# A change to a kernel

A Trainium2 kernel in Tile. Each change is traced through the code before it is run; then its result is given, and at the end why.

## The inputs

From the reference program:

~~~python
kernel_name = 'mk_prb_d2_jaxref_r8_9703f1'
~~~

The reference program's inputs, by name, type and shape:

~~~text
L0_attn_x: float32 [4, 256, 512]
L0_attn_Wq_d: float32 [512, 12]
L0_attn_bq_d: float32 [12]
L0_attn_W_qk: float32 [12, 128]
L0_attn_b_qk: float32 [128]
L0_attn_Wkv_d: float32 [512, 4]
L0_attn_bkv_d: float32 [4]
L0_attn_Wv_u: float32 [4, 512]
L0_attn_bv_u: float32 [512]
L0_attn_Wo: float32 [512, 512]
L0_attn_bo: float32 [512]
L0_ffn_W_gate: float16 [1792, 512]
L0_ffn_W_up: float16 [1792, 512]
L0_ffn_W_down: float16 [512, 1792]
L1_attn_in_proj_w: float32 [512, 2048]
L1_attn_conv_w: float32 [1024, 4]
L1_attn_conv_b: float32 [1024]
L1_attn_x_proj_w: float32 [64, 1024]
L1_attn_dt_proj_w: float32 [1024, 32]
L1_attn_dt_bias: float32 [1024]
L1_attn_A_log: float32 [1024, 16]
L1_attn_D_param: float32 [1024]
L1_attn_out_proj_w: float32 [512, 1024]
L1_attn_dt_ln_w: float32 [32]
L1_attn_B_ln_w: float32 [16]
L1_attn_C_ln_w: float32 [16]
L1_ffn_base_W: float32 [512, 512]
L1_ffn_router_W: float32 [8, 512]
L1_ffn_lora_A: float32 [8, 512, 16]
L1_ffn_lora_B: float32 [8, 16, 512]
~~~

## The kernel

This version passes the check below.

~~~python
from contextlib import ExitStack
import concourse.bass as bass
import concourse.tile as tile
from concourse import mybir
from concourse._compat import with_exitstack
F16 = mybir.dt.float16
F32 = mybir.dt.float32
F32R = mybir.dt.float32r
AF = mybir.ActivationFunctionType
ALU = mybir.AluOpType
AX = mybir.AxisListType
PSUM = bass.MemoryType.PSUM
DRAM = bass.MemoryType.DRAM
P = 128
B, S, D = 4, 256, 512
T = B * S
NTB = T // P
HC = D // P
NH, KVL, QL = 32, 4, 12
M = 1792
MC = M // P
DIN, NST, KC, RK = 1024, 16, 4, 32
DC = DIN // P
NE, LR = 8, 16
NG = 4
NB = P // NG
LN_EPS = 1e-5
RMS_EPS = 1e-6
C_ID, C_REP, C_MK, C_MQ, C_REV, C_BLK, C_END = 0, 128, 256, 260, 264, 280, 344
V_CW, V_CB, V_DB, V_AL, V_D, V_END = 0, 4, 5, 6, 22, 23
@with_exitstack
def block_kernel(
    ctx: ExitStack,
    tc: tile.TileContext,
    x_d: bass.AP,
    cst_d: bass.AP,
    wlat_d: bass.AP,
    wqk_d: bass.AP,
    blat_d: bass.AP,
    wvt_d: bass.AP,
    wo_d: bass.AP,
    bo_d: bass.AP,
    wgu_d: bass.AP,
    wd_d: bass.AP,
    inx_d: bass.AP,
    inz_d: bass.AP,
    vec_d: bass.AP,
    xp_d: bass.AP,
    dtw_d: bass.AP,
    lnw_d: bass.AP,
    ow_d: bass.AP,
    base_d: bass.AP,
    rl_d: bass.AP,
    lb_d: bass.AP,
    out_d: bass.AP,
):
    nc = tc.nc
    mm = nc.tensor.matmul
    ctx.enter_context(tc.manual_schedule())
    keep = ctx.enter_context(tc.tile_pool(name="keep", bufs=1))
    x = keep.tile([P, NTB, D], F32, name="x")
    cst = keep.tile([P, C_END], F32, name="cst")
    def load_block(tb, eng):
        eng.dma_start(x[:, tb, :], x_d[tb * P : (tb + 1) * P, :])
    load_block(0, nc.scalar)
    nc.sync.dma_start(cst, cst_d)
    load_block(1, nc.scalar)
    load_block(2, nc.sync)
    load_block(3, nc.sync)
    ident = cst[:, C_ID : C_ID + P]
    rep = cst[:, C_REP : C_REP + P]
    eps = keep.tile([P, 3], F32, name="eps")
    nc.vector.memset(eps[:, 0:1], LN_EPS)
    nc.vector.memset(eps[:, 1:2], RMS_EPS)
    nc.vector.memset(eps[:, 2:3], -1.0)
    l0 = ctx.enter_context(ExitStack())
    psmm = ctx.enter_context(tc.tile_pool(name="psmm", bufs=3, space=PSUM))
    ps0 = ExitStack()
    pssc = ps0.enter_context(tc.tile_pool(name="pssc", bufs=2, space=PSUM))
    psav = ps0.enter_context(tc.tile_pool(name="psav", bufs=1, space=PSUM))
    att = ExitStack()
    ap1 = att.enter_context(tc.tile_pool(name="att", bufs=1, side="right"))
    wlat = ap1.tile([P, HC, QL + P], F32, name="wlat")
    nc.sync.dma_start(wlat, wlat_d)
    wqk = ap1.tile([QL, 1 + 2 * P], F32, name="wqk")
    nc.sync.dma_start(wqk, wqk_d)
    blat = ap1.tile([P, 3], F32, name="blat")
    nc.sync.dma_start(blat, blat_d)
    mat = l0.enter_context(tc.tile_pool(name="mat", bufs=1))
    m_att = mat.tile([P, 2, D], F32, name="m_att")
    live = {}
    fold = ExitStack()
    make = fold.enter_context(tc.tile_pool(name="fold", bufs=1))
    bo = mat.tile([1, D + P], F32, name="bo")
    idh = ident.rearrange("p (g h r) -> p g h r", g=4, h=4)
    zq = make.tile([P, 4, 4 + P], F32, name="zq")
    nc.gpsimd.memset(zq, 0.0)
    zs = make.tile([40, 4, P], F32, name="zs")
    nc.gpsimd.memset(zs, 0.0)
    zz = make.tile([40, S], F32, name="zz")
    nc.gpsimd.memset(zz, 0.0)
    selq = ap1.tile([P, 4, 4 + P], F32R, name="selq")
    selk = ap1.tile([40, 4, P], F32R, name="selk")
    ks = ap1.tile([40, S], F32R, name="ks")
    mask = ap1.tile([P, 8], F32, name="mask")
    zk = ap1.tile([P, NTB, 56], F32, name="zk")
    nc.gpsimd.memset(zk, 0.0)
    mpl2 = []
    for i in range(2):
        t = ap1.tile([P, 2, 4, 32], F32, name=f"mpl{i}")
        nc.gpsimd.memset(t, 0.0)
        mpl2.append(t)
    def selections():
        zh = zq[:, :, 4:].rearrange("p g (h r) -> p g h r", h=4)
        for r in (0, 8):
            nc.gpsimd.tensor_copy(zh[:, :, :, r : r + 4], idh[:, :, :, 0:4])
        nc.gpsimd.tensor_copy(selq, zq)
        for h4 in range(4):
            for k in range(2):
                nc.gpsimd.tensor_copy(
                    zs[32 * k : 32 * k + 8, h4, 32 * h4 + 8 * k : 32 * h4 + 8 * k + 8].rearrange(
                        "p (a r) -> p a r", a=2
                    ),
                    ident[32 * k : 32 * k + 8, 32 * k : 32 * k + 4].unsqueeze(1)
                    .to_broadcast([8, 2, 4]),
                )
            nc.gpsimd.tensor_copy(
                zs[0:8, h4, 32 * h4 + 16 : 32 * h4 + 24], ident[0:8, 4:5].to_broadcast([8, 8])
            )
        nc.gpsimd.tensor_copy(selk, zs)
        nc.gpsimd.tensor_copy(ks, zz)
    def masks():
        nc.vector.tensor_reduce(
            mask, ident.rearrange("p (h r) -> p r h", h=4)[:, 16:24, :], AX.X, ALU.add
        )
        nc.vector.tensor_scalar_mul(mask, mask, -1.0)
    def fold_load():
        live["wvt"] = ffn.tile([P, 4, P], F32, tag="g", name="wvt", bufs=2)
        nc.sync.dma_start(live["wvt"], wvt_d)
        live["wo"] = ap1.tile([P, 4, D], F32, tag="pe", name="wo", bufs=2)
        nc.sync.dma_start(live["wo"], wo_d)
        nc.sync.dma_start(bo, bo_d)
    def fold_att(hf):
        wvt, wo = live["wvt"], live["wo"]
        pm = psmm.tile([P, D], F32, tag="mm", name="pm")
        for c in range(2):
            mm(pm, lhsT=wvt[:, 2 * hf + c, :], rhs=wo[:, 2 * hf + c, :],
               start=(c == 0), stop=(c == 1 and hf == 1))
        if hf == 0:
            mm(pm, lhsT=bo[:, D : D + P], rhs=bo[:, 0:D], start=False, stop=True)
        nc.scalar.copy(m_att[:, hf, :], pm)
    tok = {}
    def ln_begin(th):
        tok[th] = (
            ap1.tile([P, HC, 512], F32, tag="pe", name="xnT", bufs=2),
            tuple(ffn.tile([P, HC, 512], F32R, tag=f"x{n}", name=f"x{n}") for n in ("hi", "lo")),
            ap1.tile([P, 4, 2], F32, tag="ln_mv", name="mv"),
            ap1.tile([P, 4], F32, tag="ln_rs", name="rs"),
        )
    def ln_stats(th, i):
        mv = tok[th][2]
        st = ap1.tile([P, 6], F32, tag="ln_st", name="st", bufs=2)
        nc.vector.bn_stats(st, x[:, 4 * th + i, :])
        nc.vector.bn_aggr(mv[:, i, :], st)
    def ln_root(th, i, n):
        mv, rs = tok[th][2:]
        nc.scalar.activation(rs[:, i : i + n], mv[:, i : i + n, 1], AF.Sqrt, bias=eps[:, 0:1])
    def ln_scale(th, i, n):
        mv, rs = tok[th][2:]
        nc.vector.reciprocal(rs[:, i : i + n], rs[:, i : i + n])
        for k in range(i, i + n):
            xn = ap1.tile([P, D], F32, tag="ln_xn", name="xn", bufs=2)
            nc.vector.tensor_scalar(
                xn, x[:, 4 * th + k, :], mv[:, k, 0:1], rs[:, k : k + 1], ALU.subtract, ALU.mult
            )
            tok[th, k] = xn
    def ln_turn(th, i):
        xnT, (hi, lo) = tok[th][:2]
        pt = psmm.tile([P, HC, P], F32, tag="mm", name="pt")
        for hc in range(HC):
            nc.tensor.transpose(pt[:, hc, :], tok[th, i][:, hc * P : (hc + 1) * P], ident)
        w = slice(i * P, (i + 1) * P)
        nc.scalar.copy(hi[:, :, w], pt)
        nc.scalar.copy(xnT[:, :, w], pt)
        tok[th, i] = pt
    def ln_rest(th, i):
        hi, lo = tok[th][1]
        w = slice(i * P, (i + 1) * P)
        nc.vector.tensor_tensor(lo[:, :, w], tok[th, i], hi[:, :, w].bitcast(F32), ALU.subtract)
    qs, kms = {}, {}
    def latents(b):
        xnT = tok[b // 2][0][:, :, b % 2 * S : (b % 2 + 1) * S]
        pl = psmm.tile([P, 2, S], F32, tag="mm", name="pl")
        for hc in range(HC):
            mm(pl[:8, 0, :], lhsT=wlat[:, hc, QL : QL + 8], rhs=xnT[:, hc, :],
               start=(hc == 0), stop=(hc == HC - 1))
        kT = ap1.tile([8, S], F32, tag="kT", name="kT")
        nc.scalar.activation(kT, pl[:8, 0, :], AF.Identity, bias=blat[0:8, 2:3])
        nc.scalar.copy(ks[0:8, :], kT)
        nc.vector.tensor_tensor(ks[32:40, :], kT, ks[0:8, :].bitcast(F32), ALU.subtract)
        yield
        pc = psmm.tile([P, 2, S], F32, tag="mm", name="pc")
        for hc in range(HC):
            mm(pc[:QL, 0, :], lhsT=wlat[:, hc, 0:QL], rhs=xnT[:, hc, :],
               start=(hc == 0), stop=(hc == HC - 1))
        cq = ap1.tile([P, 512], F32, tag="rd", name="cq")[:QL, 0:S]
        nc.scalar.activation(cq, pc[:QL, 0, :], AF.Identity, bias=wqk[:, 0:1])
        yield
        km = ap1.tile([P, 4, S], F32R, tag="km", name="km", bufs=2)
        for h in range(2):
            p = psmm.tile([P, 2, S], F32, tag="mm", name="pkm")
            for i in range(2):
                mm(p[:, i, :], lhsT=selk[:, 2 * h + i, :], rhs=ks, start=True, stop=True)
            (nc.scalar.copy if h else nc.vector.tensor_copy)(km[:, 2 * h : 2 * h + 2, :], p)
        kms[b] = km
        yield
        pq = psmm.tile([P, 2, S], F32, tag="mm", name="pq")
        q8 = ap1.tile([P, 2, S], F32, tag="q8", name="q8")
        for hf in range(2):
            mm(pq[:, hf, :], lhsT=wqk[:, 1 + hf * P : 1 + (hf + 1) * P], rhs=cq,
               start=True, stop=True)
        for hf in range(2):
            nc.vector.tensor_scalar(
                q8[:, hf, :], pq[:, hf, :], blat[:, hf : hf + 1], 1.0 / KVL**0.5,
                ALU.add, ALU.mult,
            )
        part = [ap1.tile([P, 2, S], F32R, tag=f"q{n}", name=f"q{n}") for n in ("hi", "lo")]
        nc.scalar.copy(part[0], q8)
        nc.vector.tensor_tensor(part[1], q8, part[0].bitcast(F32), ALU.subtract)
        yield
        pz = psmm.tile([P, 2, 8], F32, tag="mm", name="pz")
        for i in range(2):
            nc.tensor.transpose(pz[:, i, :], kT[:, i * P : (i + 1) * P], ident[0:8, 0:8])
        nc.vector.tensor_copy(zk[:, 2 * b : 2 * b + 2, 24:32], pz)
        yield
        qg = ap1.tile([P, 4, 2, S], F32R, tag="qg", name="qg", bufs=2)
        qs[b] = qg
        for gq in range(4):
            p = psmm.tile([P, 2, S], F32, tag="mm", name="pqg")
            for hf in range(2):
                for k in range(2):
                    mm(p[:, hf, :], lhsT=selq[:, gq, 4 - 4 * k : 4 - 4 * k + P],
                       rhs=part[k][:, hf, :], start=(k == 0), stop=(k == 1))
            (nc.scalar.copy if gq % 2 else nc.vector.tensor_copy)(qg[:, gq], p)
            yield
    def scores_max(b, j):
        gq, hf, qb = j // 4, j // 2 % 2, j % 2
        sc = pssc.tile([P, 2, 512], F32, tag="sc", name="sc")
        for hp in range(2):
            mm(sc[:, hp, :], lhsT=qs[b][:, gq, hf, qb * P : (qb + 1) * P],
               rhs=kms[b][:, 2 * hp : 2 * hp + 2, :], start=True, stop=True)
        nc.vector.tensor_reduce(
            mpl2[b % 2][:, qb, :, 16 + 2 * gq + hf].rearrange("p (a i) -> p a i", a=2),
            sc.rearrange("p a (i k) -> p a i k", i=2), AX.X, ALU.max,
        )
    def put_max(b):
        pm = psmm.tile([P, S], F32, tag="mm", name="pmT")
        for qb in range(2):
            nc.tensor.transpose(
                pm[:, qb * P : (qb + 1) * P], mpl2[b % 2][:, qb].rearrange("p h r -> p (h r)"),
                ident,
            )
        for gq in range(4):
            for hf in range(2):
                g = 2 * gq + hf
                q = qs[b][:, gq, hf, :]
                nc.vector.scalar_tensor_tensor(
                    q, pm, mask[:, g : g + 1], q.bitcast(F32), ALU.mult, ALU.add
                )
    avs, pes = {}, {}
    def attend(b, k, t):
        c, h4 = k // 4, k % 4
        if t == 0:
            pes[b, k] = ap1.tile([P, 4, 512], F32, tag="pe", name="pe", bufs=2)
        sc = pssc.tile([P, 2, 512], F32, tag="sc", name="scT")
        for j in range(2):
            mm(sc[:, j, :], lhsT=kms[b][:, h4, c * P : (c + 1) * P], rhs=qs[b][:, 2 * t + j],
               start=True, stop=True)
        nc.scalar.activation(pes[b, k][:, 2 * t : 2 * t + 2, :], sc, AF.Exp)
    def weigh(b, k):
        c, h4 = k // 4, k % 4
        if k == 0:
            avs[b] = psav.tile([P, 2, S], F32, tag="av", name="av")
        for gq in range(4):
            mm(avs[b][32 * gq : 32 * gq + 32].rearrange("p a b -> p (a b)"),
               lhsT=zk[:, 2 * b + c, 24 - 8 * h4 : 56 - 8 * h4], rhs=pes[b, k][:, gq, :],
               start=(c == 0 and h4 == 0), stop=(c == 1 and h4 == 3))
    def normalize(b, ff):
        o8 = ap1.tile([P, 2, S], F32, tag="q8", name="o8")
        nc.scalar.copy(o8, avs[b])
        go(ff, 3)
        pd = psmm.tile([P, 2, S], F32, tag="mm", name="pden")
        mm(pd.rearrange("p a b -> p (a b)"), lhsT=rep, rhs=o8.rearrange("p a b -> p (a b)"),
           start=True, stop=True)
        rd = ap1.tile([P, 2, S], F32, tag="rd", name="rd")
        for i in range(2):
            w = slice(i * P, (i + 1) * P)
            nc.vector.reciprocal(rd[:, :, w], pd[:, :, w])
            nc.vector.tensor_tensor(
                o8ns[b // 2][:, :, b % 2 * S + i * P : b % 2 * S + (i + 1) * P],
                o8[:, :, w], rd[:, :, w], ALU.mult,
            )
            if i == 0:
                go(ff, 1)
    o8ns, hids, wgus = {}, {}, {}
    NW = 2 * MC
    def load_w(i):
        if i < 2 * NW:
            t = ffn.tile([P, HC, P], F32R, tag="wgu", name="wgu", bufs=5)
            nc.gpsimd.dma_start(t, wgu_d[i % NW // 2, :, i % 2])
            wgus[i] = t
    def gate_up(th):
        hi, lo = hids[th]
        xs = tok[th][1]
        for m in range(MC):
            for k in range(2):
                i = th * NW + 2 * m + k
                load_w(i + 4)
                if th == 0 and k == 0 and m % 2 == 1:
                    nc.gpsimd.dma_start(wd[:, m - 1 : m + 1, :], wd_d[:, m - 1 : m + 1, :])
                ps = psmm.tile([P, 512], F32, tag="mm", name="pg" if k == 0 else "pu")
                for hc in range(HC):
                    for j in range(2):
                        mm(ps, lhsT=wgus[i][:, hc, :], rhs=xs[j][:, hc, :],
                           start=(hc == 0 and j == 0), stop=(hc == HC - 1 and j == 1))
                    if hc < HC - 1:
                        yield
                if k == 0:
                    g = ffn.tile([P, 512], F32, tag="g", name="g", bufs=2)
                    nc.scalar.activation(g, ps, AF.Silu)
                else:
                    nc.vector.tensor_tensor(g, g, ps, ALU.mult)
                    nc.gpsimd.tensor_copy(hi[:, m, :], g)
                    nc.vector.tensor_tensor(lo[:, m, :], g, hi[:, m, :].bitcast(F32), ALU.subtract)
                yield
    def down(th, i):
        tb = 4 * th + i
        po = psmm.tile([P, D], F32, tag="mm", name="po")
        for hf in range(2):
            mm(po, lhsT=o8ns[th][:, hf, i * P : (i + 1) * P], rhs=m_att[:, hf, :],
               start=(hf == 0), stop=False)
        yield
        for m in range(MC):
            for j in range(2):
                mm(po, lhsT=hids[th][j][:, m, i * P : (i + 1) * P], rhs=wd[:, m, :],
                   start=False, stop=(m == MC - 1 and j == 1))
            if m < MC - 1 or th:
                yield
        nc.vector.tensor_tensor(x[:, tb, :], x[:, tb, :], po, ALU.add)
        yield
    def go(gen, n=1000):
        for _ in range(n):
            if next(gen, 1) == 1:
                break
    def hidden(th):
        o8ns[th] = hid.tile([P, 2, 512], F32, tag="o8n", name="o8n")
        hids[th] = tuple(
            hid.tile([P, MC, 512], F32R, tag=f"h{n}", name=f"h{n}") for n in ("hi", "lo")
        )
    def attention(b, ff, after, first, step, side=()):
        put_max(b)
        go(ff, first)
        side = list(side)
        for k in range(8):
            attend(b, k, 0)
            go(ff, 1)
            attend(b, k, 1)
            go(ff, 1)
            if after:
                scores_max(b + 1, 2 * k)
            if k:
                weigh(b, k - 1)
            if after:
                scores_max(b + 1, 2 * k + 1)
            go(ff, step - 2)
            if side:
                f, *args = side.pop(0)
                f(*args)
        go(ff, 1)
        weigh(b, 7)
        go(ff, 1)
        normalize(b, ff)
    ffn = att.enter_context(tc.tile_pool(name="ffn", bufs=1, side="right"))
    nc.scalar.preload_act_table_set("sqrt_and_others")
    selections()
    fold.close()
    for i in range(4):
        load_w(i)
    ln_begin(0)
    for i in range(2):
        ln_stats(0, i)
        ln_root(0, i, 1)
    for i in range(4):
        ln_scale(0, i, 1)
        ln_turn(0, i)
        if i < 2:
            ln_stats(0, i + 2)
            ln_root(0, i + 2, 1)
        if i:
            ln_rest(0, i - 1)
    ln_rest(0, 3)
    fold_load()
    for tb in range(4, NTB):
        load_block(tb, nc.sync)
    hid = l0.enter_context(tc.tile_pool(name="hid", bufs=1))
    wd = hid.tile([P, MC, D], F32R, name="wd")
    hidden(0)
    ff = gate_up(0)
    masks()
    first, second = latents(0), latents(1)
    for _ in range(9):
        go(first, 1)
        go(ff, 1)
    for j in range(16):
        scores_max(0, j)
        if j in (4, 8):
            fold_att(j // 8)
            go(ff, 1)
        else:
            go(ff, 2 if j % 3 else 1)
        if j % 2 == 1:
            go(second, 1)
    go(second)
    attention(0, ff, True, 8, 4)
    attention(1, ff, False, 8, 2, [(ln_begin, 1)] + [(ln_stats, 1, i) for i in range(4)]
              + [(ln_root, 1, 0, 4), (ln_scale, 1, 0, 2)])
    go(ff)
    ff = (0 for i in range(4) for _ in down(0, i))
    go(ff, 4)
    for i in range(4):
        ln_turn(1, i)
        go(ff, 2)
        if i == 1:
            ln_scale(1, 2, 2)
        ln_rest(1, i)
        go(ff, 1)
    first, second = latents(2), latents(3)
    for _ in range(9):
        go(first, 1)
        go(ff, 1)
    for j in range(16):
        scores_max(2, j)
        go(ff, 2)
        if j % 2 == 1:
            go(second, 1)
    go(second)
    go(ff)
    hidden(1)
    ff = gate_up(1)
    attention(2, ff, True, 10, 4)
    attention(3, ff, False, 10, 4)
    go(ff)
    att.close()
    ps0.close()
    w1 = ctx.enter_context(tc.tile_pool(name="w1", bufs=1, side="right"))
    psx = ctx.enter_context(tc.tile_pool(name="psx", bufs=1, space=PSUM))
    psy = ctx.enter_context(tc.tile_pool(name="psy", bufs=1, space=PSUM))
    psb = ctx.enter_context(tc.tile_pool(name="psb", bufs=1, space=PSUM))
    scr = ctx.enter_context(tc.tile_pool(name="scr", bufs=4, space=DRAM))
    HALF = DC // 2
    NP = DC // 2
    NU = NST // NG
    PER = DC * NU
    xns, xcs, nrms, dts, szs, crows = {}, {}, {}, {}, {}, {}
    def weights(d, c0):
        t = w1.tile([P, 2, HC, P], F32, tag="w_in", name="w_in", bufs=3)
        nc.sync.dma_start(t, d[:, c0 : c0 + 2])
        return t
    w_of = {}
    w_of["x", 0, 0] = weights(inx_d, 0)
    vec = w1.tile([P, DC, V_END], F32, name="vec")
    nc.sync.dma_start(vec, vec_d)
    w_of["x", 0, 1] = weights(inx_d, 2)
    xpw = w1.tile([P, DC, 64], F32, name="xpw")
    nc.sync.dma_start(xpw, xp_d)
    lnw = w1.tile([64, 1], F32, name="lnw")
    nc.sync.dma_start(lnw, lnw_d)
    dtw = w1.tile([RK, DIN], F32, name="dtw")
    nc.sync.dma_start(dtw, dtw_d)
    w_of["x", 0, 2] = weights(inx_d, 4)
    al = w1.tile([P, DC, NG, NST], F32, tag="u", name="al")
    for n in range(NG):
        for k in range(NG):
            nc.sync.dma_start(
                al[n * NB : (n + 1) * NB, :, k, :],
                vec_d[k * NB : (k + 1) * NB, :, V_AL : V_AL + NST],
            )
    aneg = w1.tile([P, DC, NG, NU], F32, name="aneg")
    stack = w1.tile([P, NB], F32, name="stack")
    bcsel = w1.tile([64, 2, NU, P], F32, name="bcsel")
    nc.vector.tensor_copy(
        bcsel.rearrange("p k g (n j) -> p (k g n) j", n=NG),
        ident[0:64, RK : RK + 2 * NST].unsqueeze(2).to_broadcast([64, 2 * NST, NB]),
    )
    nc.vector.tensor_reduce(stack, ident.rearrange("p (n j) -> p j n", n=NG), AX.X, ALU.add)
    dgs = w1.tile([P, DC, P], F32, name="dgs")
    pads = []
    for i in range(2):
        t = w1.tile([P, 2, KC - 1 + S], F32, name=f"pad{i}")
        nc.gpsimd.memset(t[:, :, 0 : KC - 1], 0.0)
        pads.append(t)
    decay = []
    def decay_tile(pool):
        t = pool.tile([P, NG, S], F32, name=f"decay{len(decay)}")
        nc.gpsimd.memset(t[:, :, 0:1], 0.0)
        decay.append(t)
    decay_tile(w1)
    decay_tile(w1)
    ysum = psy.tile([P, S], F32, name="ysum")
    brow = psb.tile([P, NU, S], F32, name="brow")
    def odd(b):
        return act if b % 2 else w1
    def exp_set():
        nc.scalar.preload_act_table_set("natural_log_exp_and_others")
    def norm_stats(b):
        mv = w1.tile([P, 2, 2], F32, tag="mv1", name="mv1", bufs=2)
        for i in range(2):
            st = w1.tile([P, 6], F32, tag="st1", name="st1", bufs=2)
            nc.vector.bn_stats(st, x[:, 2 * b + i, :])
            nc.vector.bn_aggr(mv[:, i, :], st)
        rs = w1.tile([P, 2], F32, tag="rsn", name="rsn", bufs=2)
        nc.scalar.activation(rs, mv[:, :, 1], AF.Sqrt, bias=eps[:, 0:1])
        exp_set()
        live["ln", b] = mv, rs
    def norm_scale(b):
        mv, rs = live["ln", b]
        nc.vector.reciprocal(rs, rs)
        sh = w1.tile([P, 2], F32, tag="sh1", name="sh1", bufs=2)
        nc.vector.scalar_tensor_tensor(sh, mv[:, :, 0], -1.0, rs, ALU.mult, ALU.mult)
        out = []
        for i in range(2):
            t = w1.tile([P, D], F32, tag="xnt", name="xnt", bufs=2)
            nc.scalar.activation(t, x[:, 2 * b + i, :], AF.Identity, bias=sh[:, i : i + 1],
                                 scale=rs[:, i : i + 1])
            out.append(t)
        live["xnt", b] = out
    def norm_turn(b, i):
        pt = psmm.tile([P, HC, P], F32, tag="mm", name="pt")
        for hc in range(HC):
            nc.tensor.transpose(pt[:, hc, :], live["xnt", b][i][:, hc * P : (hc + 1) * P], ident)
        live["pt", b, i] = pt
    def norm_copy(b, i):
        if i == 0:
            xns[b] = odd(b).tile([P, HC, S], F32, tag="xn1T", name="xn1T")
        nc.scalar.copy(xns[b][:, :, i * P : (i + 1) * P], live["pt", b, i])
    def px_mm(b, p, i):
        if i == 0:
            live["px", b, p] = psmm.tile([P, 2, S], F32, tag="mm", name="px")
        w, px = w_of["x", b, p], live["px", b, p]
        for hc in range(HC):
            mm(px[:, i, :], lhsT=w[:, i, hc, :], rhs=xns[b][:, hc, :],
               start=(hc == 0), stop=(hc == HC - 1))
    def conv_in(b, p):
        px = live["px", b, p]
        nc.scalar.copy(pads[p % 2][:, :, KC - 1 :], px)
        for i in range(2):
            v = vec[:, 2 * p + i, :]
            nc.scalar.activation(px[:, i, :], px[:, i, :], AF.Identity, bias=v[:, V_CB : V_CB + 1],
                                 scale=v[:, V_CW + KC - 1 : V_CW + KC])
    def conv_taps(b, p):
        if p == 0:
            xcs[b] = odd(b).tile([P, DC, S], F32, tag="xc", name="xc")
        px = live["px", b, p]
        for k in range(KC - 1):
            for i in range(2):
                nc.vector.scalar_tensor_tensor(
                    px[:, i, :] if k < KC - 2 else xcs[b][:, 2 * p + i, :],
                    pads[p % 2][:, i, k : k + S],
                    vec[:, 2 * p + i, V_CW + k : V_CW + k + 1],
                    px[:, i, :], ALU.mult, ALU.add,
                )
    def conv_silu(b, z=None):
        nc.scalar.activation(xcs[b], xcs[b], AF.Silu)
        if z is not None:
            gate_silu(*z)
        else:
            exp_set()
    def pp_mm(b, h):
        if h == 0:
            live["pp"] = psmm.tile([P, 2, S], F32, tag="mm", name="pp")
        for c in range(h * HALF, (h + 1) * HALF):
            mm(live["pp"][:64, 0, :], lhsT=xpw[:, c, :], rhs=xcs[b][:, c, :],
               start=(c == 0), stop=(c == DC - 1))
    def pp_square(b):
        pp = live["pp"]
        sq = w1.tile([64, S], F32, tag="sq", name="sq")
        nc.scalar.activation(sq, pp[:64, 0, :], AF.Square)
        mm(pp[:64, 1, :], lhsT=cst[:64, C_BLK : C_BLK + 64], rhs=sq, start=True, stop=True)
        live["rs"] = w1.tile([64, S], F32, tag="sq", name="rs1")
        nc.scalar.activation(live["rs"], pp[:64, 1, :], AF.Sqrt, bias=eps[:64, 1:2])
        exp_set()
    def pp_norm(b):
        rs = live["rs"]
        nc.vector.reciprocal(rs, rs)
        nrms[b] = w1.tile([64, S], F32, tag="nrm", name="nrm")
        nc.vector.scalar_tensor_tensor(
            nrms[b], live["pp"][:64, 0, :], lnw[:, 0:1], rs, ALU.mult, ALU.mult
        )
    def b_rows(b, i):
        for g in (2 * i, 2 * i + 1):
            mm(brow[:, g, :], lhsT=bcsel[:, 0, g, :], rhs=nrms[b], start=True, stop=True)
    def c_rows(b, i):
        pc = psmm.tile([P, 2, S], F32, tag="mm", name="pcr")
        for j in range(2):
            mm(pc[:, j, :], lhsT=bcsel[:, 1, 2 * i + j, :], rhs=nrms[b], start=True, stop=True)
        if i == 0:
            crows[b] = odd(b).tile([P, NU, S], F32, tag="cr", name="cr")
        nc.scalar.copy(crows[b][:, 2 * i : 2 * i + 2, :], pc)
    def step_in(b, h, q):
        if q == 0:
            dts[b, h] = odd(h).tile([P, HALF, S], F32, tag="dt", name="dt")
            live["u"] = w1.tile([P, HALF, S], F32, tag="u", name="u")
        pd = psmm.tile([P, 2, S], F32, tag="mm", name="pdt")
        for i in range(2):
            c = h * HALF + 2 * q + i
            mm(pd[:, i, :], lhsT=dtw[:, c * P : (c + 1) * P], rhs=nrms[b][0:RK, :],
               start=True, stop=True)
        for i in range(2):
            j = 2 * q + i
            db = vec[:, h * HALF + j, V_DB : V_DB + 1]
            nc.scalar.activation(live["u"][:, j, :], pd[:, i, :], AF.Abs, bias=db)
            nc.scalar.activation(dts[b, h][:, j, :], pd[:, i, :], AF.Relu, bias=db)
    def step_exp(b, h, q=slice(0, 4)):
        if q.start == 0:
            live["lw"] = w1.tile([P, HALF, S], F32, tag="lw", name="lw")
            live["e"] = w1.tile([P, HALF, S], F32, tag="e", name="e")
        u, w, e = (live[n][:, q, :] for n in ("u", "lw", "e"))
        nc.scalar.activation(u, u, AF.Exp, scale=-1.0)
        nc.scalar.activation(w, u, AF.Identity, bias=1.0)
        nc.scalar.activation(e, w, AF.Identity, bias=eps[:, 2:3])
        nc.scalar.activation(w, w, AF.Ln)
    def step_out(b, h, q, k):
        s = slice(2 * q, 2 * q + 2)
        e, dt = live["e"][:, s, :], dts[b, h][:, s, :]
        if k == 0:
            nc.gpsimd.tensor_tensor(e, live["u"][:, s, :], e, ALU.subtract)
        elif k == 1:
            nc.gpsimd.tensor_tensor(e, e, live["lw"][:, s, :], ALU.add)
        else:
            nc.gpsimd.tensor_tensor(dt, dt, e, ALU.add)
            send("dt", b, 2 * h + q, dt)
    def step_x(b, p):
        du = w1.tile([P, 2, S], F32, tag="xnt", name="du", bufs=2)
        q = 2 * (p % (NP // 2))
        nc.gpsimd.tensor_tensor(
            du, dts[b, p // (NP // 2)][:, q : q + 2, :], xcs[b][:, 2 * p : 2 * p + 2, :], ALU.mult
        )
        send("du", b, p, du)
    def send(n, b, p, t):
        live[n, b, p] = scr.tile([2, P, S], F32, tag=n, name=f"{n}d")
        nc.sync.dma_start(live[n, b, p].rearrange("c p t -> p c t"), t)
    def spread(n, b, c):
        t = w1.tile([P, NG, S], F32, tag=f"{n}s", name=f"{n}s", bufs=2)
        src = live[n, b, c // 2][c % 2].rearrange("(k j) t -> j k t", k=NG)
        for i in range(NG):
            nc.sync.dma_start(t[i * NB : (i + 1) * NB], src)
        live[n + "s", b, c] = t
    def pz_mm(b, p, i):
        if i == 0:
            live["pz", b, p] = psmm.tile([P, 2, S], F32, tag="mm", name="pz1")
        w, pz = w_of["z", b, p], live["pz", b, p]
        for hc in range(HC):
            mm(pz[:, i, :], lhsT=w[:, i, hc, :], rhs=xns[b][:, hc, :],
               start=(hc == 0), stop=(hc == HC - 1))
    def gate_silu(b, h):
        for q in range(2):
            p = h * (NP // 2) + q
            szs[b, p] = act.tile([P, 2, S], F32, tag="sz", name="sz", bufs=4)
            nc.scalar.activation(szs[b, p], live["pz", b, p], AF.Silu)
        exp_set()
    def decays(u):
        b, c, g = u // PER, u % PER // NU, u % NU
        da = decay[u % len(decay)]
        for k in range(NG):
            nc.scalar.activation(da[:, k, 1:], live["dts", b, c][:, k, 1:], AF.Exp,
                                 scale=aneg[:, c, k, g : g + 1])
    def scan_in(u):
        b, c, g = u // PER, u % PER // NU, u % NU
        bx = psx.tile([P, NG, S], F32, tag="bx", name="bx")
        nc.vector.tensor_tensor(
            bx, brow[:, g, :].unsqueeze(1).to_broadcast([P, NG, S]), live["dus", b, c], ALU.mult
        )
        live["bx"] = bx
    def scan(u, parts=1):
        b, c, g = u // PER, u % PER // NU, u % NU
        da, bx = decay[u % len(decay)], live["bx"]
        h = act.tile([P, NG, S], F32, tag="h", name="h", bufs=2)
        hc = act.tile([P, NG, S], F32, tag="hc", name="hc", bufs=3)
        for k in range(parts):
            n = slice(k * NG // parts, (k + 1) * NG // parts)
            nc.vector.tensor_tensor_scan(
                h[:, n].rearrange("p n t -> p (n t)"), da[:, n].rearrange("p n t -> p (n t)"),
                bx[:, n].rearrange("p n t -> p (n t)"), 0.0, ALU.mult, ALU.add,
            )
            nc.gpsimd.tensor_tensor(
                hc[:, n], h[:, n],
                crows[b][:, g, :].unsqueeze(1).to_broadcast([P, NG // parts, S]), ALU.mult,
            )
        live["hc", u] = hc
    def states_sum(u):
        b, c, g = u // PER, u % PER // NU, u % NU
        hc = live.pop(("hc", u))
        if g == 0:
            mm(ysum, lhsT=dgs[:, c, :], rhs=xcs[b][:, c, :], start=True, stop=False)
        for k in range(NG):
            mm(ysum[k * NB : (k + 1) * NB, :], lhsT=stack, rhs=hc[:, k, :],
               start=False, stop=(g == NU - 1))
    def close_chunk(b, c):
        nc.vector.tensor_tensor(
            xcs[b][:, c, :], ysum, szs[b, c // 2][:, c % 2, :], ALU.mult
        )
    def router(b, i):
        if i == 0:
            live["ml"] = act.tile([P, 2, NE + P], F32, tag="ml", name="ml")
        pr = psmm.tile([P, NE + P], F32, tag="mm", name="pr")
        for hc in range(HC):
            mm(pr, lhsT=xns[b][:, hc, i * P : (i + 1) * P], rhs=rl[:, hc, :],
               start=(hc == 0), stop=(hc == HC - 1))
        nc.scalar.copy(live["ml"][:, i, :], pr)
    m1 = w1.tile([P, 2], F32, name="m1")
    b2 = w1.tile([P, 2], F32, name="b2")
    ex = w1.tile([P, 2, NE], F32, name="ex")
    sel2 = w1.tile([P, 2, NE], F32, name="sel2")
    rev = cst[:, C_REV : C_REV + 2 * NE].rearrange("p (i e) -> p i e", e=NE)
    def over(v):
        return v.unsqueeze(2).to_broadcast([P, 2, NE])
    def first_of(out, tmp, val, top):
        nc.vector.tensor_reduce(top, val, AX.X, ALU.max)
        nc.vector.tensor_tensor(tmp, val, over(top), ALU.is_equal)
        nc.vector.tensor_tensor(tmp, tmp, rev, ALU.mult)
        nc.vector.tensor_reduce(m1, tmp, AX.X, ALU.max)
        nc.vector.tensor_tensor(out, tmp, over(m1), ALU.is_equal)
    def route_exp(b):
        lg = live["ml"][:, :, 0:NE]
        nc.vector.tensor_reduce(m1, lg, AX.X, ALU.max)
        nc.vector.tensor_tensor(ex, lg, over(m1), ALU.subtract)
        nc.scalar.activation(ex, ex, AF.Exp)
    def route(b):
        w = psx.tile([P, NG, S], F32, tag="bx", name="w")
        m2 = w[:, 0, 0:2]
        sel, best, tmp = (
            w[:, k, 0 : 2 * NE].rearrange("p (i e) -> p i e", e=NE) for k in (1, 2, 3)
        )
        first_of(sel, sel, ex, m2)
        nc.vector.scalar_tensor_tensor(best, sel, -4.0, ex, ALU.mult, ALU.add)
        first_of(sel2, tmp, best, b2)
        nc.vector.tensor_tensor(sel, sel, sel2, ALU.add)
        nc.vector.tensor_tensor(sel, sel, ex, ALU.mult)
        nc.vector.tensor_tensor(m2, m2, b2, ALU.add)
        nc.vector.reciprocal(b2, m2)
        nc.vector.scalar_tensor_tensor(sel, sel, 2.0, over(b2), ALU.mult, ALU.mult)
        mid = act.tile([P, 2, NE, LR], F32, tag="mid", name="mid")
        for i in range(2):
            nc.vector.tensor_tensor(
                mid[:, i], live["ml"][:, i, NE:].rearrange("p (e r) -> p e r", r=LR),
                sel[:, i, :].unsqueeze(2).to_broadcast([P, NE, LR]), ALU.mult,
            )
        live["mid"] = mid
    def expert_turn(b):
        pt = psmm.tile([P, S], F32, tag="mm", name="pt1")
        for i in range(2):
            nc.tensor.transpose(
                pt[:, i * P : (i + 1) * P], live["mid"][:, i].rearrange("p e r -> p (e r)"), ident
            )
        live["mt"] = act.tile([P, S], F32, tag="mt", name="mt")
        nc.scalar.copy(live["mt"], pt)
    def dense(b, i, k):
        if k == 0:
            live["po", b, i] = psmm.tile([P, D], F32, tag="mm", name="po1")
        for hc in (2 * k, 2 * k + 1):
            mm(live["po", b, i], lhsT=xns[b][:, hc, i * P : (i + 1) * P], rhs=bw[:, hc, :],
               start=(hc == 0), stop=False)
    def expert_out(b, i):
        mm(live["po", b, i], lhsT=live["mt"][:, i * P : (i + 1) * P], rhs=lb,
           start=False, stop=False)
    def out_mm(b, i, c):
        mm(live["po", b, i], lhsT=xcs[b][:, c, i * P : (i + 1) * P], rhs=ow[:, c, :],
           start=False, stop=(c == DC - 1))
    def out_x(b, i):
        tb = 2 * b + i
        nc.vector.tensor_tensor(x[:, tb, :], x[:, tb, :], live.pop(("po", b, i)), ALU.add)
        nc.sync.dma_start(out_d[tb * P : (tb + 1) * P, :], x[:, tb, :])
    def load_x(b, p):
        w_of["x", b, p] = weights(inx_d, 2 * p)
    def load_z(b, p):
        w_of["z", b, p] = weights(inz_d, 2 * p)
    norm_stats(0)
    ff = (0 for i in range(4) for _ in down(1, i))
    go(ff, 10)
    norm_scale(0)
    for i in range(2):
        norm_turn(0, i)
        norm_copy(0, i)
    go(ff, 3)
    for p in range(NP):
        for i in range(2):
            px_mm(0, p, i)
        conv_in(0, p)
        conv_taps(0, p)
        if p == 0:
            load_x(0, 3)
            for c in range(DC):
                nc.gpsimd.tensor_scalar(
                    dgs[:, c, :], ident, vec[:, c, V_D : V_D + 1], 1.0, ALU.mult, ALU.mult
                )
        elif p < 3:
            load_z(0, p - 1)
            go(ff, 4 - p)
    conv_silu(0)
    go(ff, 14)
    for n in range(NG):
        w = slice(n * NB, (n + 1) * NB)
        nc.scalar.activation(
            aneg[w], al[w].rearrange("p c k (g n) -> p c k g n", n=NG)[:, :, :, :, n], AF.Exp
        )
    nc.gpsimd.tensor_scalar(aneg, aneg, -1.0, 1.0, ALU.mult, ALU.mult)
    pp_mm(0, 0)
    pp_mm(0, 1)
    pp_square(0)
    pp_norm(0)
    go(ff, 11)
    for q in range(2):
        step_in(0, 0, q)
        step_exp(0, 0, slice(2 * q, 2 * q + 2))
        for k in range(3):
            step_out(0, 0, q, k)
        spread("dt", 0, q)
        step_x(0, q)
        spread("du", 0, q)
    for i in range(2):
        b_rows(0, i)
        c_rows(0, i)
    go(ff, 4 * (MC + 2) - 44)
    scan_in(0)
    l0.close()
    act = ctx.enter_context(tc.tile_pool(name="act", bufs=1))
    decay_tile(act)
    bw = act.tile([P, HC, D], F32, name="bw")
    rl = act.tile([P, HC, NE + P], F32, name="rl")
    lb = act.tile([P, D], F32, name="lb")
    ow = act.tile([P, DC, D], F32, name="ow")
    nc.sync.dma_start(rl, rl_d)
    nc.sync.dma_start(bw, base_d)
    nc.sync.dma_start(lb, lb_d)
    nc.sync.dma_start(ow, ow_d)
    at = {}
    def put(b, s, f, *a):
        at.setdefault(b * PER + s, []).append((f, a))
    for b in range(B):
        nxt = b + 1
        if b:
            for c in range(DC):
                put(b, c // 2, out_mm, b - 1, 1, c)
            put(b, 5, out_x, b - 1, 1)
            put(b, 3, dense, b - 1, 0, 0)
            put(b, 4, dense, b - 1, 0, 1)
            put(b, 4, expert_out, b - 1, 0)
            for c in range(DC):
                put(b, 5 + c // 2, out_mm, b - 1, 0, c)
            put(b, 10, out_x, b - 1, 0)
        else:
            for p in range(2):
                for i in range(2):
                    put(b, p, pz_mm, b, p, i)
            put(b, 2, gate_silu, b, 0)
        put(b, 1, step_in, b, 1, 0)
        put(b, 2, step_in, b, 1, 1)
        put(b, 3, step_exp, b, 1)
        for q in range(2):
            for k in range(3):
                put(b, 5 + 3 * q + k, step_out, b, 1, q, k)
        for p in (2, 3):
            put(b, 3 * p + 2, step_x, b, p)
        for c in range(2, DC):
            put(b, 4 * c - 6, spread, "dt", b, c)
            put(b, 4 * c - 4, spread, "du", b, c)
        put(b, 10, load_z, b, 2)
        put(b, 12, load_z, b, 3)
        for p in (2, 3):
            for i in range(2):
                put(b, 9 + 2 * p + i, pz_mm, b, p, i)
        if nxt == B:
            put(b, 17, gate_silu, b, 1)
        else:
            put(b, 1, norm_stats, nxt)
            put(b, 2, norm_scale, nxt)
            put(b, 5, norm_turn, nxt, 0)
            put(b, 6, norm_copy, nxt, 0)
            put(b, 6, norm_turn, nxt, 1)
            put(b, 7, norm_copy, nxt, 1)
            for p in range(NP):
                put(b, 2 + 2 * p, load_x, nxt, p)
                for i in range(2):
                    put(b, 8 + 2 * p + i, px_mm, nxt, p, i)
                put(b, 10 + 2 * p, conv_in, nxt, p)
                put(b, 11 + 2 * p, conv_taps, nxt, p)
            put(b, 18, conv_silu, nxt, (b, 1))
            put(b, 19, pp_mm, nxt, 0)
            put(b, 20, pp_mm, nxt, 1)
            put(b, 21, pp_square, nxt)
            put(b, 22, pp_norm, nxt)
            put(b, 23, step_in, nxt, 0, 0)
            put(b, 24, step_in, nxt, 0, 1)
            put(b, 24, step_exp, nxt, 0)
            for q in range(2):
                for k in range(3):
                    put(b, 25 + 3 * q + k, step_out, nxt, 0, q, k)
            put(b, 26, load_z, nxt, 0)
            put(b, 28, load_z, nxt, 1)
            for p in range(2):
                for i in range(2):
                    put(b, 28 + 2 * p + i, pz_mm, nxt, p, i)
            put(nxt, 0, gate_silu, nxt, 0)
            put(b, 28, spread, "dt", nxt, 0)
            put(b, 28, step_x, nxt, 0)
            put(b, 29, spread, "du", nxt, 0)
            put(b, 25, c_rows, nxt, 0)
            put(b, 25, c_rows, nxt, 1)
            put(b, 30, b_rows, nxt, 0)
            put(b, 31, spread, "dt", nxt, 1)
            put(b, 31, step_x, nxt, 1)
            put(nxt, 0, b_rows, nxt, 1)
            put(nxt, 0, spread, "du", nxt, 1)
        e = 0 if nxt < B else -14
        put(b, e + 19, router, b, 0)
        put(b, e + 20, router, b, 1)
        put(b, e + 21, route_exp, b)
        put(b, e + 22, route, b)
        put(b, e + 24, expert_turn, b)
        if nxt == B:
            put(b, 18, dense, b, 0, 0)
            put(b, 19, dense, b, 0, 1)
            put(b, 19, expert_out, b, 0)
            e = -6
        put(b, e + 26, dense, b, 1, 0)
        put(b, e + 27, dense, b, 1, 1)
        put(b, e + 27, expert_out, b, 1)
    total = B * PER
    late = []
    decays(0)
    decays(1)
    for u in range(total + 2):
        if u + 2 < total:
            decays(u + 2)
        for f, a in at.get(u, ()):
            f(*a)
        if u < total:
            if u:
                scan_in(u)
        last = u - 2
        if last >= 0 and last % NU == NU - 1:
            c = last % PER // NU
            close_chunk(last // PER, c)
            if last // PER == B - 1:
                late.append(c)
        if u < total:
            scan(u, 1 if u < total - 1 else 4)
            if u == 0:
                go(ff)
        if late and u >= total - PER + 22:
            c = late.pop(0)
            for i in range(2):
                out_mm(B - 1, i, c)
        if 1 <= u <= total:
            states_sum(u - 1)
    for i in range(2):
        for c in late:
            out_mm(B - 1, i, c)
        out_x(B - 1, i)
def _layout(i):
    import numpy as np
    def f32(shape):
        return np.zeros(shape, np.float32)
    def chunked(w, n=P):
        return w.reshape(-1, n, w.shape[1]).transpose(1, 0, 2)
    row = np.arange(P)
    hh, r, h4 = row // 8, row % 8, (row // 8) % 4
    cst = f32((P, C_END))
    cst[:, C_ID : C_ID + P] = np.eye(P)
    cst[:, C_REP : C_REP + P] = (r[:, None] == 4) & (hh[:, None] == hh[None, :])
    mask = h4[:, None] == np.arange(4)[None, :]
    cst[:, C_MK : C_MK + 4] = mask
    cst[:, C_MQ : C_MQ + 4] = np.where(r[:, None] == 4, -1.0, 1.0) * mask
    cst[:, C_REV : C_REV + 2 * NE] = np.tile(np.arange(NE, 0, -1), 2)[None, :]
    for a, z in ((0, RK), (RK, RK + NST), (RK + NST, RK + 2 * NST)):
        cst[a:z, C_BLK + a : C_BLK + z] = 1.0 / (z - a)
    wlat = f32((D, QL + P))
    wlat[:, :QL] = i["L0_attn_Wq_d"]
    wqk = f32((QL, 1 + 2 * P))
    wqk[:, 0] = i["L0_attn_bq_d"]
    blat = f32((P, 3))
    w4 = i["L0_attn_W_qk"].reshape(QL, 2, 16, KVL)
    b4 = i["L0_attn_b_qk"].reshape(2, 16, KVL)
    for k in range(KVL):
        wlat[:, QL + k :: 8] = i["L0_attn_Wkv_d"][:, k : k + 1]
        wqk[:, 1 + k :: 8] = w4[:, :, :, k].reshape(QL, 32)
        blat[k::8, 0:2] = b4[:, :, k].T
        blat[k::8, 2] = i["L0_attn_bkv_d"][k]
    blat[4::8, 2] = 1.0
    blat[5::8, 2] = 1.0
    wvt = f32((NH, 16, 16, 8))
    wv = i["L0_attn_Wv_u"].reshape(KVL, NH, 16)
    for h in range(NH):
        wvt[h, :, h % 16, :KVL] = wv[:, h, :].T
        wvt[h, :, h % 16, KVL] = i["L0_attn_bv_u"][h * 16 : (h + 1) * 16]
    bo = f32((1, D + P))
    bo[0, :D] = i["L0_attn_bo"]
    bo[0, D + 5] = 1.0
    wgu = np.stack([i["L0_ffn_W_gate"], i["L0_ffn_W_up"]])
    wgu = wgu.reshape(2, MC, P, HC, P).transpose(1, 4, 0, 3, 2)
    w_in = i["L1_attn_in_proj_w"].reshape(HC, P, 2, DC, P).transpose(2, 1, 3, 0, 4)
    vec = np.concatenate(
        [i["L1_attn_conv_w"], i["L1_attn_conv_b"][:, None], i["L1_attn_dt_bias"][:, None],
         i["L1_attn_A_log"], i["L1_attn_D_param"][:, None]], axis=1,
    )
    lora_a = i["L1_ffn_lora_A"].transpose(1, 0, 2).reshape(D, NE * LR)
    return {
        "x": i["L0_attn_x"].reshape(T, D),
        "cst": cst,
        "wlat": chunked(wlat),
        "wqk": wqk,
        "blat": blat,
        "wvt": wvt.reshape(4, P, P).transpose(1, 0, 2),
        "wo": chunked(i["L0_attn_Wo"]),
        "bo": bo,
        "wgu": wgu,
        "wd": chunked(i["L0_ffn_W_down"].T),
        "inx": w_in[0],
        "inz": w_in[1],
        "vec": chunked(vec),
        "xp": chunked(i["L1_attn_x_proj_w"].T),
        "dtw": i["L1_attn_dt_proj_w"].T,
        "lnw": np.concatenate(
            [i["L1_attn_dt_ln_w"], i["L1_attn_B_ln_w"], i["L1_attn_C_ln_w"]]
        )[:, None],
        "ow": chunked(i["L1_attn_out_proj_w"].T),
        "base": chunked(i["L1_ffn_base_W"].T),
        "rl": chunked(np.concatenate([i["L1_ffn_router_W"].T, lora_a], axis=1)),
        "lb": i["L1_ffn_lora_B"].reshape(NE * LR, D),
    }
def kernel(**inputs):
    import numpy as np
    import concourse.bacc as bacc
    from concourse.bass_utils import run_bass_kernel_spmd
    laid = _layout({k: np.asarray(v) for k, v in inputs.items()})
    nc = bacc.Bacc("TRN2", target_bir_lowering=False, num_devices=1)
    arrays, args = {}, []
    for name, a in laid.items():
        a = np.ascontiguousarray(a)
        arrays[f"in_{name}"] = a
        args.append(
            nc.dram_tensor(f"in_{name}", a.shape, mybir.dt.from_np(a.dtype), kind="ExternalInput").ap()
        )
    args.append(nc.dram_tensor("out_0", (T, D), F32, kind="ExternalOutput").ap())
    with tile.TileContext(nc) as tc:
        block_kernel(tc, *args)
    r = run_bass_kernel_spmd(nc, [arrays], core_ids=[0])
    return r.results[0]["out_0"].reshape(B, S, D)
~~~

## The check

Each version is built for the chip and then run in the instruction-level simulator with its race detector on. The run must end, and the outputs must be finite and agree with the reference within bounds. A version can fail by a data race, a semaphore race, a deadlock, NaN or inf, wrong values, a read of memory that it has not written, or a refusal by the build. The simulator fills memory that was never written with NaN and refuses most reads of bytes that still belong to an earlier tile. Tile gives a tile its slot at its first write; tiles of one tag take their slots in the order in which the code first writes them, while other ready work may be reordered; a deadlock over slots is found when the kernel is built.

## Change 1, to the kernel above

~~~diff
--- before.py
+++ after.py
@@ -507,7 +507,7 @@
     decay_tile(w1)
     decay_tile(w1)
     ysum = psy.tile([P, S], F32, name="ysum")
-    brow = psb.tile([P, NU, S], F32, name="brow")
+    brow = [psb.tile([P, 2, S], F32, name=f"brow{i}") for i in range(2)]
     def odd(b):
         return act if b % 2 else w1
     def exp_set():
@@ -598,7 +598,7 @@
         )
     def b_rows(b, i):
         for g in (2 * i, 2 * i + 1):
-            mm(brow[:, g, :], lhsT=bcsel[:, 0, g, :], rhs=nrms[b], start=True, stop=True)
+            mm(brow[i][:, g % 2, :], lhsT=bcsel[:, 0, g, :], rhs=nrms[b], start=True, stop=True)
     def c_rows(b, i):
         pc = psmm.tile([P, 2, S], F32, tag="mm", name="pcr")
         for j in range(2):
@@ -662,9 +662,8 @@
         for hc in range(HC):
             mm(pz[:, i, :], lhsT=w[:, i, hc, :], rhs=xns[b][:, hc, :],
                start=(hc == 0), stop=(hc == HC - 1))
-    def gate_silu(b, h):
-        for q in range(2):
-            p = h * (NP // 2) + q
+    def gate_silu(b, *ps):
+        for p in ps:
             szs[b, p] = act.tile([P, 2, S], F32, tag="sz", name="sz", bufs=4)
             nc.scalar.activation(szs[b, p], live["pz", b, p], AF.Silu)
         exp_set()
@@ -678,7 +677,7 @@
         b, c, g = u // PER, u % PER // NU, u % NU
         bx = psx.tile([P, NG, S], F32, tag="bx", name="bx")
         nc.vector.tensor_tensor(
-            bx, brow[:, g, :].unsqueeze(1).to_broadcast([P, NG, S]), live["dus", b, c], ALU.mult
+            bx, brow[g // 2][:, g % 2, :].unsqueeze(1).to_broadcast([P, NG, S]), live["dus", b, c], ALU.mult
         )
         live["bx"] = bx
     def scan(u, parts=1):
@@ -824,13 +823,14 @@
         step_exp(0, 0, slice(2 * q, 2 * q + 2))
         for k in range(3):
             step_out(0, 0, q, k)
+        step_x(0, q)
         spread("dt", 0, q)
-        step_x(0, q)
         spread("du", 0, q)
-    for i in range(2):
-        b_rows(0, i)
-        c_rows(0, i)
+    b_rows(0, 0)
+    c_rows(0, 0)
     go(ff, 4 * (MC + 2) - 44)
+    b_rows(0, 1)
+    c_rows(0, 1)
     scan_in(0)
     l0.close()
     act = ctx.enter_context(tc.tile_pool(name="act", bufs=1))
@@ -849,20 +849,22 @@
     for b in range(B):
         nxt = b + 1
         if b:
+            put(b, 0, b_rows, b, 1)
+            put(b, 0, spread, "du", b, 1)
             for c in range(DC):
                 put(b, c // 2, out_mm, b - 1, 1, c)
             put(b, 5, out_x, b - 1, 1)
-            put(b, 3, dense, b - 1, 0, 0)
-            put(b, 4, dense, b - 1, 0, 1)
-            put(b, 4, expert_out, b - 1, 0)
+            put(b, 4, dense, b - 1, 0, 0)
+            put(b, 5, dense, b - 1, 0, 1)
+            put(b, 5, expert_out, b - 1, 0)
             for c in range(DC):
-                put(b, 5 + c // 2, out_mm, b - 1, 0, c)
-            put(b, 10, out_x, b - 1, 0)
+                put(b, 6 + c, out_mm, b - 1, 0, c)
+            put(b, 15, out_x, b - 1, 0)
         else:
             for p in range(2):
                 for i in range(2):
-                    put(b, p, pz_mm, b, p, i)
-            put(b, 2, gate_silu, b, 0)
+                    put(b, 2 * p + i, pz_mm, b, p, i)
+        put(b, 0 if b else 4, gate_silu, b, 0, 1)
         put(b, 1, step_in, b, 1, 0)
         put(b, 2, step_in, b, 1, 1)
         put(b, 3, step_exp, b, 1)
@@ -876,65 +878,67 @@
             put(b, 4 * c - 4, spread, "du", b, c)
         put(b, 10, load_z, b, 2)
         put(b, 12, load_z, b, 3)
-        for p in (2, 3):
+        for p, at_i, at_g in ((2, (14, 15), 16), (3, (19, 21), 23)):
             for i in range(2):
-                put(b, 9 + 2 * p + i, pz_mm, b, p, i)
-        if nxt == B:
-            put(b, 17, gate_silu, b, 1)
-        else:
+                put(b, at_i[i], pz_mm, b, p, i)
+            if p == 3 or nxt == B:
+                put(b, at_g, gate_silu, b, p)
+        if nxt < B:
             put(b, 1, norm_stats, nxt)
             put(b, 2, norm_scale, nxt)
-            put(b, 5, norm_turn, nxt, 0)
-            put(b, 6, norm_copy, nxt, 0)
-            put(b, 6, norm_turn, nxt, 1)
-            put(b, 7, norm_copy, nxt, 1)
+            put(b, 3, norm_turn, nxt, 0)
+            put(b, 4, norm_copy, nxt, 0)
+            put(b, 4, norm_turn, nxt, 1)
+            put(b, 5, norm_copy, nxt, 1)
             for p in range(NP):
-                put(b, 2 + 2 * p, load_x, nxt, p)
+                put(b, 2 * p, load_x, nxt, p)
                 for i in range(2):
-                    put(b, 8 + 2 * p + i, px_mm, nxt, p, i)
-                put(b, 10 + 2 * p, conv_in, nxt, p)
-                put(b, 11 + 2 * p, conv_taps, nxt, p)
-            put(b, 18, conv_silu, nxt, (b, 1))
-            put(b, 19, pp_mm, nxt, 0)
-            put(b, 20, pp_mm, nxt, 1)
-            put(b, 21, pp_square, nxt)
-            put(b, 22, pp_norm, nxt)
-            put(b, 23, step_in, nxt, 0, 0)
-            put(b, 24, step_in, nxt, 0, 1)
-            put(b, 24, step_exp, nxt, 0)
+                    put(b, 6 + 2 * p + i, px_mm, nxt, p, i)
+                put(b, 8 + 2 * p, conv_in, nxt, p)
+                put(b, 9 + 2 * p, conv_taps, nxt, p)
+            put(b, 16, conv_silu, nxt, (b, 2))
+            put(b, 17, pp_mm, nxt, 0)
+            put(b, 18, pp_mm, nxt, 1)
+            put(b, 19, pp_square, nxt)
+            put(b, 20, pp_norm, nxt)
+            put(b, 21, step_in, nxt, 0, 0)
+            put(b, 22, step_in, nxt, 0, 1)
+            put(b, 22, c_rows, nxt, 0)
+            put(b, 23, step_exp, nxt, 0)
+            put(b, 23, c_rows, nxt, 1)
             for q in range(2):
                 for k in range(3):
-                    put(b, 25 + 3 * q + k, step_out, nxt, 0, q, k)
-            put(b, 26, load_z, nxt, 0)
-            put(b, 28, load_z, nxt, 1)
-            for p in range(2):
-                for i in range(2):
-                    put(b, 28 + 2 * p + i, pz_mm, nxt, p, i)
-            put(nxt, 0, gate_silu, nxt, 0)
-            put(b, 28, spread, "dt", nxt, 0)
-            put(b, 28, step_x, nxt, 0)
+                    put(b, 24 + 3 * q + k, step_out, nxt, 0, q, k)
+            put(b, 27, step_x, nxt, 0)
+            put(b, 27, spread, "dt", nxt, 0)
             put(b, 29, spread, "du", nxt, 0)
-            put(b, 25, c_rows, nxt, 0)
-            put(b, 25, c_rows, nxt, 1)
+            put(b, 30, step_x, nxt, 1)
             put(b, 30, b_rows, nxt, 0)
             put(b, 31, spread, "dt", nxt, 1)
-            put(b, 31, step_x, nxt, 1)
-            put(nxt, 0, b_rows, nxt, 1)
-            put(nxt, 0, spread, "du", nxt, 1)
-        e = 0 if nxt < B else -14
-        put(b, e + 19, router, b, 0)
-        put(b, e + 20, router, b, 1)
-        put(b, e + 21, route_exp, b)
-        put(b, e + 22, route, b)
-        put(b, e + 24, expert_turn, b)
-        if nxt == B:
-            put(b, 18, dense, b, 0, 0)
-            put(b, 19, dense, b, 0, 1)
-            put(b, 19, expert_out, b, 0)
-            e = -6
-        put(b, e + 26, dense, b, 1, 0)
-        put(b, e + 27, dense, b, 1, 1)
-        put(b, e + 27, expert_out, b, 1)
+            put(b, 23, load_z, nxt, 0)
+            put(b, 25, load_z, nxt, 1)
+            for k, u in enumerate((27, 28, 29, 31)):
+                put(b, u, pz_mm, nxt, k // 2, k % 2)
+            put(b, 16, router, b, 0)
+            put(b, 20, router, b, 1)
+            put(b, 22, route_exp, b)
+            put(b, 23, route, b)
+            put(b, 24, expert_turn, b)
+            put(b, 25, dense, b, 1, 0)
+            put(b, 26, dense, b, 1, 1)
+            put(b, 27, expert_out, b, 1)
+        else:
+            put(b, 6, router, b, 0)
+            put(b, 7, router, b, 1)
+            put(b, 9, route_exp, b)
+            put(b, 10, route, b)
+            put(b, 12, expert_turn, b)
+            put(b, 17, dense, b, 0, 0)
+            put(b, 18, dense, b, 0, 1)
+            put(b, 18, expert_out, b, 0)
+            put(b, 20, dense, b, 1, 0)
+            put(b, 21, dense, b, 1, 1)
+            put(b, 21, expert_out, b, 1)
     total = B * PER
     late = []
     decays(0)
~~~

### Trace

1. Hunks in order.
- `brow` goes from one [P,NU,S] PSUM tile (2 banks) to two [P,2,S] tiles of 2048 bytes, one bank each. `b_rows` and `scan_in` index it by `g // 2` and `g % 2`.
- `gate_silu(b, *ps)` takes pair numbers (tags "sz", "mm").
- Prologue: `step_x` now precedes `spread("dt")`, and `b_rows(0,1)`/`c_rows(0,1)` move after `go(ff, 20)`.
- Block start: `b_rows(b,1)` and `spread du` are put by their own block. `dense(b-1,0,*)` moves to 4 and 5, `out_mm(b-1,0,c)` from `5 + c // 2` to `6 + c`, and `out_x(b-1,0)` to 15. For b=0, `pz_mm` goes to 0..3 and the gate to 4.
- Later: `pz_mm` goes to 14, 15, 19, 21 with gates at 16 and 23. Norm, loads, `px_mm`, conv, pp and step work mostly moves about two units earlier (tags "xn1T", "xc", "w_in", "mm").

2. PSUM banks: psmm 3, psx 4×256×4 = 4096 bytes = 2, psy 1, psb 1+1. The sum is 8 of 8. The names `brow0` and `brow1` are distinct, in the same form as `pad{i}`, of which both tiles live together in a bufs=1 pool. g=0 maps to brow[0][:,0], g=3 to brow[1][:,1]. `b_rows(b,i)` with g=2i and 2i+1 writes exactly those halves, so reader and writer agree.

3. Is brow overwritten too early? `b_rows(nxt,0)` at 30 rewrites g=0,1. The last reader is `scan_in` at unit 29 (g=1), issued before it. `b_rows(nxt,1)` at the next unit 0 follows `scan_in` at 31 (g=3), and its first reader is unit 2. The order in code gives Tile the right dependencies.

4. "sz" has 4 slots. `conv_silu(nxt, (b, 2))` calls `gate_silu(b, 2)`, and p=3 is gated at 23. `close_chunk(b,4)` comes at unit 21 and chunk 6 at unit 29, so each value exists first. Pair 2 at 16 needs one of four slots, and only pairs 0, 1 and 2 of the block are then live.

5. "w_in", 3 slots: x0@0, x1@2, x2@4, x3@6. x0 is last read by `px_mm` at 7, so the sync queue waits for a TensorE instruction placed later in the code. Before the change the same held: x3@8, x0 last read @9. Nothing PE needs up to unit 7 sits behind that load: `spread dt` c=3 is put earlier in unit 6. So a forward wait is acceptable where it closes no loop. z2@10 takes x1's slot (last read 9) and z3@12 takes x2's (11).

6. "mm", 3 slots, block b=1. On entry po(0,1), pz(1,0) and pz(1,1) are live; the gate at unit 0 frees two. u3: pt0. u4: po(0,0), making three, then `norm_copy` 0 and `norm_turn` 1. u5: out_x frees po(0,1). u8 to u13 hold po(0,0) plus two px. u14: po(0,0), px3, pz2. u15 frees two. The count stays at three.

7. "xn1T" is bufs=1 in `odd(b)`, so xns[2] needs the slot of xns[0]. `norm_copy(2,0)` is at block 1 unit 4, while the last reader of xns[0] is `dense(0,0,1)` at unit 5. ScalarE therefore waits for PE at unit 5. PE first has `norm_turn(2,1)` at unit 4, which needs an mm slot: pt0 is held by the blocked copy, but po(0,1) is freed by `out_x(0,1)` at unit 5 on VectorE. That instruction needs scan(4), whose `decays(4)` was issued at unit 2. No loop is forced here; the chain is tight.

8. The same question for "xc": `xcs[b] = odd(b).tile([P, DC, S], F32, tag="xc", name="xc")`, bufs=1, so xcs[2] takes the slot of xcs[0] in w1. It is first written by `conv_taps(nxt, 0)`, whose k=2 tap writes `xcs[b][:, 2 * p + i, :]`. The new position is `put(b, 9 + 2 * p, conv_taps, nxt, p)`: block 1, unit 9.

9. Readers of xcs[0]: `out_mm(0,0,c)` has `lhsT=xcs[b][:, c, i * P : (i + 1) * P]`, now at `put(b, 6 + c, out_mm, b - 1, 0, c)`. c=0 is at 6, c=3 at 9, c=4 at 10, c=7 at 13. The tile is released only after all its accessors, so not before unit 13. Before the change the last one was at 5+3=8 and `conv_taps` at 11, which was in order.

10. Does this forward wait close a loop, unlike step 5? `tc.manual_schedule()` is in force, and VectorE's queue is strict FIFO according to the Trainium skill's PSUM page.
- VectorE in block 1 unit 9: `conv_taps(2,0)` is called from the `at` list, before `scan_in(u)` and `scan(u)` of that unit. It waits for `out_mm(0,0,7)` on PE at unit 13.
- PE before that: `states_sum(u-1)` ends every unit. At unit 10 it is `states_sum` of unit 9, reading `hc` of unit 9.
- That `hc` is a GpSimd product of `h`, which `tensor_tensor_scan` of unit 9 writes on VectorE, behind the blocked `conv_taps`.
So VectorE u9 waits for PE u13, PE u13 stands behind PE u10, and PE u10 waits for VectorE u9 after conv_taps. The loop is closed.

11. Could another slot serve? "xc" has no bufs argument and w1 has bufs=1. xcs[1] lives in `act`, another pool. Could block 0 avoid it? There nxt=1 is the first use in `act`, so it passes; block 1 is the first trip that meets the loop, and block 2 (xcs[3] against xcs[1]) would repeat it.

12. Remaining places. crows[nxt] at 22 replaces crows[b-1], last read in block b-1, so it is free. "nrm" at 20 replaces nrms[b], whose last reader is `step_in(b,1,1)` at 2 or `b_rows(b,1)` at 0: free. "dt" for h=0 is written at 21; its old reader is `step_x` in the previous block. `step_x(nxt,0)` at 27 follows step_out k=2 at 26, and `step_x(nxt,1)` at 30 follows 29.

13. Weighing: banks, indices and the other tags hold. The xc slot wait is a cycle between the VectorE and PE queues, independent of timing as long as the manual order is kept. The forecast is a slot deadlock, found when the kernel is built.

Verdict before the run: it deadlocks (chance of passing: 6 in 100).

### Result

The version deadlocked.

~~~text
DeadlockException: Deadlock detected!
Tile xc_3782 (needed by I-3787, InstTensorScalarPtr from kernel.py::566) is waiting for a slot of tag 'xc' (without tag= or offset=, a tile's tag is its name) of pool 'w1' (bufs=1); all of that tag's slots are held by xc_2332.
If the tiles on a line above must be live at the same time, raise bufs= for their tag or give some of them another tag.
  line 1059, in kernel: with tile.TileContext(nc) as tc:
~~~

## Trying a fix

Steps 8 to 10 found it: the message's xc_3782, wanted by I-3787 at line 566, is likely xcs[2] in `conv_taps`, and xc_2332, holding the single 'xc' slot of w1, likely xcs[0]. The `out_mm` readers at `6 + c` must finish before unit 9.

~~~diff
--- before.py
+++ after.py
@@ -859,5 +859,5 @@
             put(b, 5, expert_out, b - 1, 0)
             for c in range(DC):
-                put(b, 6 + c, out_mm, b - 1, 0, c)
+                put(b, 5 + c // 2, out_mm, b - 1, 0, c)
             put(b, 15, out_x, b - 1, 0)
         else:
~~~

The last reader of the old xc now stands at unit 8, ahead of `conv_taps` at 9, in blocks 1 and 2 alike. At unit 5 `dense` and `expert_out` are put before the first `out_mm`, so the PSUM group still opens with `start=True`. No tile is added; po still lives from 4 to 15, and the mm count stays at three. The remaining risk is a later slot loop that this deadlock hid; counts of sz, w_in and mm in blocks 2 and 3 show none. Chance of passing: 88 in 100.

The patched version passed the check.

The run confirms that the build and the simulator accept units 5 to 8 for these `out_mm`; it was not run on a chip. The patch cures the fault and gives up only the one-matmul-per-unit spread of the change. "must finish before unit 9" is too strong: c=3 at unit 9 is put ahead of `conv_taps`. A second 'xc' slot is another place to mend, if space allows. `out_x` at 15 was not tested alone.

## Why change 1 failed

A tile's slot is given out at the first write and comes back after the last access, so under `manual_schedule` with bufs=1 the write waits in its queue for the old readers. This rests on the code, the slot rule printed under the check, and the message; the Trainium skill's PSUM page adds strict FIFO for VectorE and program order for matmuls. Only xcs[0] and xcs[2] are ever placed under 'xc' in w1, so the two tiles that the message names are these. Before the change the last reader stood at 5+3 = 8 and the first write at 11, which protected these lines.

On a chip. The build stops while the instructions are being ordered, so no program exists and nothing reaches a chip.

The trace in hindsight. The forecast was right. Steps 8 to 10 decided it: unit 9 for the first write, unit 13 for the last read, and the return path through `states_sum`. The message does not print the ring of step 10.

Step 4 is false in "only pairs 0, 1 and 2 of the block are then live": `close_chunk(b,1)` reads pair 0 last at unit 9, so at unit 16 only pairs 1 and 2 are live. Its conclusion stands.

The patched version leaves the "w_in" and "xn1T" lines as the change set them and differs only in the units of `out_mm(b-1,0,c)`. Its pass shows that the waits of steps 5 and 7 close no loop there.

To carry over. When a manual schedule moves a tile's first write earlier or its old readers later, compare the unit of that write with the last reader of the tile holding the slot. If the reader comes later, follow its queue back to see whether it needs work issued behind the blocked write.
